# A change to a kernel

A Trainium2 kernel in raw Bass. Each change is traced through the code before it is run; then its result is given, and at the end why.

## The inputs

From the reference program:

~~~python
kernel_name = 'mk_macaron_d2_jaxref_r8_43f048'
~~~

The reference program's inputs, by name, type and shape:

~~~text
L0_attn_x: float32 [4, 512, 256]
L0_attn_Wq: float32 [256, 256]
L0_attn_bq: float32 [256]
L0_attn_Bq: float32 [16, 256]
L0_attn_Aq: float32 [256, 16]
L0_attn_Wk: float32 [256, 256]
L0_attn_bk: float32 [256]
L0_attn_Bk: float32 [16, 256]
L0_attn_Ak: float32 [256, 16]
L0_attn_Wv: float32 [256, 256]
L0_attn_bv: float32 [256]
L0_attn_Bv: float32 [16, 256]
L0_attn_Av: float32 [256, 16]
L0_attn_Wo: float32 [256, 256]
L0_attn_bo: float32 [256]
L0_attn_Bo: float32 [16, 256]
L0_attn_Ao: float32 [256, 16]
L0_ffn_W_base: float32 [256, 256]
L0_ffn_b_base: float32 [256]
L0_ffn_W_router: float32 [8, 256]
L0_ffn_A_w: float32 [8, 8, 256]
L0_ffn_B_w: float32 [8, 256, 8]
L1_attn_wq_down: float32 [256, 96]
L1_attn_q_norm_w: float32 [96]
L1_attn_wq_up: float32 [96, 2048]
L1_attn_wq_rope: float32 [96, 1024]
L1_attn_wkv_down: float32 [256, 64]
L1_attn_kv_norm_w: float32 [64]
L1_attn_wkv_up: float32 [64, 4096]
L1_attn_wk_rope: float32 [256, 64]
L1_attn_wo: float32 [2048, 256]
L1_ffn_gate_weight: float32 [32, 128, 256]
L1_ffn_up_weight: float32 [32, 128, 256]
L1_ffn_down_weight: float32 [32, 256, 128]
L1_ffn_topk_idx: int32 [2048, 4]
L1_ffn_topk_weight: float32 [2048, 4]
~~~

## The kernel

This version passes the check below. Parts that the changes do not touch are left out, as marked.

~~~python
from contextlib import ExitStack
import numpy as np
import concourse.bass as bass
from concourse import mybir
F32 = mybir.dt.float32
BF16 = mybir.dt.bfloat16
I32 = mybir.dt.int32
U32 = mybir.dt.uint32
ALU = mybir.AluOpType
ACT = mybir.ActivationFunctionType
AX = mybir.AxisListType.X
ds = bass.ds
P = 128
B, L, D = 4, 512, 256
TILES = B * L // P
TPB = L // P
KD = D // P
class Link:
    def __init__(self, eng, sem, tick=None):
        self.eng, self.sem, self.base, self.n, self.tick = eng, sem, 0, 0, tick
    def body(self, base):
        self.base, self.n = base, 0
    def __call__(self, ins):
        self.n += 1
        ins.then_inc(self.sem, 1)
        self.eng.wait_ge(self.sem, self.base + self.n)
# ... lines 27 to 38 left out
        link(dve.scalar_tensor_tensor(out=t, in0=y, scalar=-0.5, in1=y, op0=ALU.mult, op1=ALU.mult))
        link(dve.tensor_tensor(t, t, v, ALU.mult))
        link(dve.scalar_tensor_tensor(out=y, in0=t, scalar=1.5, in1=y, op0=ALU.add, op1=ALU.mult))
def row_scales(dve, link, r):
    for t in range(TILES):
        ins = dve.bn_aggr(r.mv[:, 2 * t:2 * t + 2], r.stats[:, 6 * t:6 * t + 6])
# ... lines 45 to 53 left out
        ins = dve.bn_stats(r.stats[:, ds(6 * t, 6)], r.x[:, ds(t * D, D)])
    return ins
class Rows:
    def __init__(self, ctx, nc):
        def sb(n, cols):
            return ctx.enter_context(nc.sbuf_tensor(n, [P, cols], F32))
        self.x, self.stats, self.mv = sb("x", TILES * D), sb("x_stats", 6 * TILES), sb("x_mv", 2 * TILES)
        self.var, self.rstd, self.tmp = sb("x_var", TILES), sb("x_rstd", TILES), sb("x_tmp", TILES)
NE, TOPK, INTER = 32, 4, 128
NC = TILES * TOPK
NBLK = 96
assert NBLK >= B * L * TOPK // P + NE - 1
class Scales:
    def __init__(self, ctx, nc, tag, cols):
        def sb(n, w):
            return ctx.enter_context(nc.sbuf_tensor(f"{tag}_{n}", [P, w], F32))
# ... lines 70 to 78 left out
        ins = dve.bn_aggr(sc.mv[:, 2 * j:2 * j + 2], r.stats[:, 6 * t:6 * t + 6])
# ... lines 80 to 84 left out
def normal_rows(dve, x, b, mv, rstd, first, out, ready):
    for j in range(TPB):
        t = b * TPB + j
        dve.tensor_scalar(out[:, j * D:(j + 1) * D], x[:, t * D:(t + 1) * D], mv[:, 2 * (first + j):2 * (first + j) + 1],
                          rstd[:, first + j:first + j + 1], ALU.subtract, ALU.mult).then_inc(ready, 1)
def split3(pool, step, src, rest, hi, mid, lo, done):
    step(pool.tensor_copy(hi, src))
    step(pool.tensor_tensor(rest, src, hi, ALU.subtract))
    step(pool.tensor_copy(mid, rest))
    pool.tensor_tensor(lo, rest, mid, ALU.subtract).then_inc(done, 1)
def stay_warm(pe, bank, ident, n):
    for _ in range(n):
        pe.matmul(bank[:, 0:P], ident[:, :], ident[:, :], start=True, stop=True, skip_group_check=True)
def scatter(pool, c, slot, rows_dram, row, done):
    pool.indirect_dma_start(out=rows_dram, out_offset=bass.IndirectOffsetOnAxis(ap=slot[:, c:c + 1], axis=0),
                            in_=row, in_offset=None).then_inc(done, 16)
# ... lines 101 to 107 stand in the diff
    Q_PART, K_PART = (0, 0, 1, 1, 0, 2), (0, 1, 0, 1, 2, 0)
    iota8, NREST = iota[:, 0:E], len(rest_loads(None, None))
# ... lines 110 to 113 left out
    PTS = 32
    x = r.x
    TO, NRM, SPLIT, MX = (1, 9, 17, 25), (2, 10, 18, 26), 0, (4, 12, 20, 28)
    F1, F2 = 20, 33
    TX, GM, GAP, GA, GB, TH, LM, LA, ST, SB, SE, XD = 1, (2, 3, 4, 5), 6, 7, 8, 9, 10, 11, {1: 12, 2: 13}, 14, 16, 18
    QSC, QLN, QT, QK, QV = (7, 11), 13, 14, 15, 17
    AT, OP, OA, OST, OSC = 19, 20, 21, 23, (29, 30)
# ... lines 121 to 159 left out
    with ExitStack() as ctx:
        def sb(n, shape, dt=F32):
            return ctx.enter_context(nc.sbuf_tensor(f"a0_{n}", shape, dt))
        def ps(n, cols=512):
            return ctx.enter_context(nc.psum_tensor(f"a0_{n}", [P, cols], F32))
        def sem(n):
            return sem_of(f"a0_{n}")
        QS = ring[:, 0:SLOT].bitcast(BF16)
        KS = ring[:, SLOT:2 * SLOT].bitcast(BF16)
        W, CHUNKS = NE * NC, NE * NC // 512
        free = 2 * SLOT
        def scratch(cols, dt=F32):
            nonlocal free
            t = ring[:, free:free + (cols if dt != BF16 else cols // 2)]
            free += cols if dt != BF16 else cols // 2
# ... lines 175 to 188 stand in the diff
        gap, ex, den, g1, g2 = (sb(n, [P, 4]) for n in ("gap", "ex", "den", "g1", "g2"))
        oh, G = sb("oh", [P, 32]), sb("G", [P, 32])
        hid, hidT = sb("hid", [P, TPB * E * R]), sb("hidT", [E * R + 1, L])
        xn, xT, xd = sb("xn", [P, TPB * D]), sb("xT", [P, KD * L]), sb("xd", [P, TPB * D])
        qf, rest, part = sb("qf", [P, 2 * L]), sb("rest", [P, L]), sb("part", [P, 2 * 3 * L], BF16)
        V = sb("V", [P, 3 * TPB * H * 32])
        Pr = sb("P", [P, 2 * HPG * L])
        mx = [sb(f"mx{i}", [P, 16]) for i in range(2)]
        mrest, mterm, identb = sb("mrest", [P, 16]), sb("mterm", [P, TPB * NR], BF16), sb("identb", [P, P], BF16)
        stripes, blank = Pr[0:3, 0:4 * L].bitcast(BF16)[:, 0:7 * L], Pr[:, 4 * L:8 * L]
        blanked, wiped = sem("blanked"), [sem(f"wiped{i}") for i in range(2)]
# ... lines 200 to 205 stand in the diff
            "dstep", "pstep", "ptick", "u_ready", "u_free", "s_ready", "exp_done", "pv_done", "o_copied", "t_ready",
            "t_free", "w_ready"))
        w_free = [sem(f"w_free{i}") for i in range(2)]
        (fn_ready, main_read, h_copied, gap_ready, ex_ready, h_gated, an_ready, xd_ready, o_read, biased, qf_ready, part_ready,
         mterm_ready, striped, pads_in, max_up, hid_ones) = (sem(n) for n in (
             "fn_ready", "main_read", "h_copied", "gap_ready", "ex_ready", "h_gated", "an_ready", "xd_ready", "o_read",
# ... lines 212 to 221 stand in the diff
            eng.wait_ge(t_ready, t_index[key] + 1)
        def emptied(eng, key):
# ... lines 224 to 232 left out
        def _(pe):
# ... lines 234 to 247 left out
            def side(i, p):
                for key in turn_units(i, p):
# ... lines 250 to 275 left out
                    else:
                        pe.wait_ge(o_copied, key[1] + 1)
# ... lines 278 to 331 left out
            def values(st):
                g, kt = st // 4, st % 4
                if kt == 0:
                    if g >= 1:
                        pe.wait_ge(o_copied, g)
# ... lines 337 to 346 left out
                ins.then_inc(pv_done, 1)
            def count():
                pe.wait_ge(hot_ready, 1)
                for q in range(CHUNKS):
                    c = slice(q * 512, (q + 1) * 512)
                    if q >= 2:
                        pe.wait_ge(drained, q - 1)
                    pe.matmul(psU[q % 2][:, :], oneb, hot[:, c], start=True, stop=True)
                    pe.matmul(psS[q % 2][:, :], lessb, hot[:, c], start=True, stop=True).then_inc(counted, 1)
            def absorb(lo, hi):
                if lo == 0:
                    pe.wait_ge(rest_in, 16 * NREST)
                    pe.wait_ge(drained, CHUNKS)
# ... lines 360 to 365 left out
            pe.wait_ge(first_in, 16 * len(first_loads))
            pe.wait_ge(hid_ones, 1)
            stay_warm(pe, psO, ident, 14)
            for i, p in points:
# ... lines 370 to 381 left out
                    if live(g - 2):
                        score(g - 2, kt, n)
# ... lines 384 to 392 stand in the diff
                    kind = key[0]
                    if kind == "o":
                        continue
                    turned(act, key)
                    if kind == "mx":
                        g = key[1]
                        o = (g // 4 % 2) * SLOT + (g % 4) * HPG * L
                        act.copy(QS[NT:KC, o:o + HPG * L].rearrange("r (c q) -> r c q", q=L),
                                 psT[NT:KC, :].unsqueeze(1).to_broadcast([NR, HPG, L])).then_inc(t_free, 1)
# ... lines 402 to 412 left out
                for key in main_units(i, p):
# ... lines 414 to 418 left out
                    elif kind == "qk":
                        _, b, c = key
                        produced(act, key)
                        if 4 * b + c >= 2:
                            act.wait_ge(part_ready, 4 * b + c - 1)
# ... lines 424 to 428 left out
                    elif kind == "v":
                        _, b, u = key
                        produced(act, key)
                        if b == 0 and u == 0:
                            act.wait_ge(v_padded, 1)
                        if b >= 3:
                            act.wait_ge(pv_done, 16 * (b - 2))
# ... lines 436 to 442 left out
                if i == -2 and p == F1 + GAP:
                    for q in range(CHUNKS):
                        act.wait_ge(counted, q + 1)
                        c = slice(q * 512, (q + 1) * 512)
                        act.copy(counts[:, c], psU[q % 2][:, :])
                        act.copy(cums[:, c], psS[q % 2][:, :]).then_inc(drained, 1)
            for i, p in points:
                g, kt = 4 * i + p // 8, p // 2 % 4
                for c in (2 * (p % 2), 2 * (p % 2) + 1):
                    if live(g - 2):
                        st = 4 * (g - 2) + kt
                        act.wait_ge(s_ready, 4 * st + c + 1)
                        if st >= 2 and c == 0:
                            act.wait_ge(pv_done, st - 1)
# ... lines 457 to 459 left out
                        act.activation(Pr[:, o:o + L], psS[c % 2][:, :], ACT.Exp).then_inc(exp_done, 1)
                if p % 8 == 0 and live(g - 3):
                    act.wait_ge(pv_done, 4 * (g - 2))
                    if g - 3 >= 1:
                        turned(act, ("o", g - 4))
                    act.copy(Osb[:, :], psO[:, :]).then_inc(o_copied, 1)
                side(i, p)
        @block.vector
        def _(dve):
# ... lines 469 to 489 left out
            def gates_end(n, b):
# ... lines 491 to 498 left out
                dve.tensor_tensor(hv, hv, G[:, :].unsqueeze(2).to_broadcast([P, 32, R]), ALU.mult).then_inc(h_gated, 1)
            def normalise(g):
# ... lines 501 to 506 left out
                dve.tensor_tensor(ao.rearrange("p t (a d) -> p t a d", d=HD), o[:, :, :, 0:HD],
                                  rc.unsqueeze(3).to_broadcast([P, TPB, HPG, HD]), ALU.mult).then_inc(t_free, 1)
            def first_rows(b):
                if b == 0:
                    dve.wait_ge(first_in, 16 * len(first_loads))
                    link(row_stats(dve, r, b))
                    batch_scales(dve, link, r, b, sa)
                    normal_rows(dve, x, b, sa.mv, sa.rstd, 0, fxn, fn_ready)
                else:
# ... lines 516 to 522 stand in the diff
                                  iota[:, 0:NE].unsqueeze(2).to_broadcast([P, NE, NC]), ALU.is_equal).then_inc(hot_ready, 1)
            def absorb(lo, hi):
                if lo == 0:
                    dve.wait_ge(rest_in, 16 * NREST)
                    dve.tensor_scalar(bias_qk[:, 0:KD], bias_qk[:, 0:KD], HD ** -0.5, None, ALU.mult)
                for n in range(lo, hi):
                    k, c = ABSORB[n]
# ... lines 530 to 541 stand in the diff
            def bases():
                dve.wait_ge(scanned, 1)
                dve.memset(start[:, 0:1], 0.0)
                link(dve.tensor_copy(start[:, 1:NE], ec(run)[:, 0:NE - 1, NC - 1]))
                link(dve.tensor_tensor(cnt, ec(run)[:, :, NC - 1], start, ALU.subtract))
                link(dve.tensor_scalar(cnti, cnt, float(P - 1), None, ALU.add))
                link(dve.tensor_scalar(cnti, cnti, 7, None, ALU.logical_shift_right))
                link(dve.tensor_copy(nbf, cnti))
                link(dve.tensor_tensor_scan(bend, one[:, 0:1].to_broadcast([P, NE]), nbf, 0.0, ALU.mult, ALU.add))
# ... lines 551 to 557 stand in the diff
                o = (c % 2) * 3 * L
                dve.wait_ge(qf_ready, c + 1)
                if c >= 2:
                    dve.wait_ge(part_saved[c % 2], 16 * (c // 2))
                split3(dve, link, qf[:, (c % 2) * L:(c % 2 + 1) * L], rest[:, :], part[:, o:o + L],
                       part[:, o + L:o + 2 * L], part[:, o + 2 * L:o + 3 * L], part_ready)
            def add(key, b, u):
                produced(dve, key)
                xj = x[:, (b * TPB + 2 * u) * D:(b * TPB + 2 * u + 2) * D]
                return dve.tensor_tensor(xj, bank(key)[:, :], xj, ALU.add).then_inc(free_of(key), 1)
# ... lines 568 to 574 left out
            def side(i, p):
# ... lines 576 to 584 left out
                if i == -2 and p == F1 + TH:
                    dve.wait_ge(rows_in, 16)
# ... lines 587 to 595 left out
                if i == -1 and p == F1 + TH:
                    scan()
# ... lines 598 to 605 stand in the diff
                        turned(dve, (("x", 1, 3, 1), ("q", 3, KD - 1), ("x", 2, 1, 1), ("x", 2, 2, 1))[b])
                    if n == 1:
# ... lines 608 to 610 left out
                for j, step in enumerate(GM):
# ... lines 612 to 636 left out
                if ffn_at(i, p, XD) and ffn_at(i, p, XD)[0] == 2:
                    b = ffn_at(i, p, XD)[1]
                    if b >= 1:
                        dve.wait_ge(placed[(b - 1) % 2], 16 * TPB * TOPK * ((b - 1) // 2 + 1))
# ... lines 641 to 672 left out
            for i, p in points:
                g, kt = 4 * i + p // 8, p // 2 % 4
                for qt in (2 * (p % 2), 2 * (p % 2) + 1):
                    if live(g):
                        n = 16 * g + 4 * kt + qt
                        dve.wait_ge(u_ready, n + 1)
# ... lines 679 to 684 stand in the diff
            pool.memset(blank, 0.0).then_inc(blanked, 1)
            step(pool.memset(stripes, 0.0))
            pool.memset(stripes[:, 3 * L:4 * L], -1.0).then_inc(striped, 1)
            step(pool.memset(V[:, :], 0.0))
            pool.memset(V[:, :].rearrange("p (n c) -> p n c", c=32)[:, :, HD:HD + 1], 1.0).then_inc(v_padded, 1)
            def route(part):
                if part == 0:
                    pool.wait_ge(drained, CHUNKS)
                    pool.wait_ge(scanned, 1)
                    pool.wait_ge(based, 1)
                    step(pool.tensor_tensor(cums, cums, run, ALU.add))
                    step(pool.tensor_tensor(ec(cums), ec(cums), off.unsqueeze(2).to_broadcast([P, NE, NC]), ALU.add))
                elif part == 1:
                    step(pool.tensor_tensor(cums, cums, hot, ALU.mult))
                    n = W
                    while n > NC:
                        n //= 2
                        step(pool.tensor_tensor(cums[:, 0:n], cums[:, 0:n], cums[:, n:2 * n], ALU.add))
                else:
# ... lines 704 to 716 stand in the diff
                    xj = x[:, (b * TPB + j) * D:(b * TPB + j + 1) * D]
                    pool.tensor_tensor(xj, xj, bias_o, ALU.add).then_inc(biased, 1)
                pool.wait_ge(biased, TPB * (b + 1))
            def terms(b, c):
                n, o = 4 * b + c, (c % 2) * 3 * L
                if n == 4:
                    pool.wait_ge(part_ready, 4)
# ... lines 724 to 728 left out
                pool.wait_ge(part_ready, n + 1)
            def rows(b, lo, hi):
# ... lines 731 to 739 left out
                if b < B - 1 or hi == TPB * TOPK:
                    pool.wait_ge(placed[b % 2], 16 * (b // 2 * TPB * TOPK + hi))
            for i in range(0, B + 2):
                b = i + 1
                if i == 0:
                    pool.wait_ge(rest_in, 16 * NREST)
                if i < B:
                    bias(i)
# ... lines 748 to 755 stand in the diff
                if 0 <= i - 2 < B:
                    rows(i - 2, 0, TPB * TOPK)
        @block.sync
        def _(sp):
            for dst, src in first_loads:
                sp.dma_start(dst, src).then_inc(first_in, 16)
# ... lines 762 to 768 stand in the diff
                sp.dma_start(KS[NT + 3 * c:NT + 3 * c + 3, :].rearrange("r (n q) -> r n q", q=HPG * L),
                             stripes[:, (3 - c) * L:(7 - c) * L].unsqueeze(1).to_broadcast([3, n, HPG * L])
# ... lines 771 to 778 left out
            for i in range(-2, B + 2):
                b = i + 1
                if 0 <= b < B:
                    for u in range(2):
                        for which in range(2):
                            sp.wait_ge(part_ready, 4 * b + 2 * u + which + 1)
# ... lines 785 to 791 left out
                        for dst, which, order in ((QS, 0, Q_PART), (KS, 1, K_PART)):
                            for t, c in enumerate(order):
                                o = (b % 2) * SLOT + u * SLOT // 2
                                sp.dma_start(dst[HD * t:HD * t + HD, o:o + SLOT // 2].rearrange("d (h q) -> d h q", q=L),
                                             part_dram[b, which, c, u * P:(u + 1) * P, :].rearrange("(h d) q -> d h q", d=HD)
                                             ).then_inc(terms_in[u], 16)
                if i == 0:
                    sp.wait_ge(owned, 1)
                    sp.dma_start(block_expert[0:1, :], owner[0:NBLK, 0:1]).then_inc(owner_in, 16)
                    sp.wait_ge(zeroed, 1)
                    clear(1, zero)
                if i == 2:
# ... lines 804 to 823 stand in the diff
    GU, DW = weights[:, 0:NE * KD * 2 * INTER], weights[:, NE * KD * 2 * INTER:]
    GRP, NX, NP, NY = 4, 2, 4, 8
    NGRP = NBLK // GRP
    with ExitStack() as ctx:
        def sb(n, shape, dt=F32):
            return ctx.enter_context(nc.sbuf_tensor(f"{tag}_{n}", shape, dt))
        def ps(n):
            return [ctx.enter_context(nc.psum_tensor(f"{tag}_{n}{i}", [P, 512], F32)) for i in range(2)]
        def sem(n):
            return sem_of(f"{tag}_{n}")
# ... lines 834 to 837 left out
        turned, xT_ready, gu_done, sg_ready, hm_ready, h_turned, hT_ready, y_done, y_copied, added = (
            sem(n) for n in ("turned", "xT_ready", "gu_done", "sg_ready", "hm_ready",
                             "h_turned", "hT_ready", "y_done", "y_copied", "added"))
        made, kept = sem("made"), latent.kept if latent is not None else None
        block_in = [sem(f"block_in{i}") for i in range(NX)]
        saved = [sem(f"saved{i}") for i in range(NY)]
        picked = [sem(f"picked{i}") for i in range(NP)]
        @block.sync
        def _(sp):
            def load(g):
# ... lines 848 to 850 left out
                sp.dma_start(xg[:, o:o + GRP * D].rearrange("p (j d) -> p j d", d=D),
                             rows_dram[g * GRP * P:(g + 1) * GRP * P, :].rearrange("(j p) d -> p j d", p=P)
# ... lines 853 to 858 stand in the diff
                for dst, src in latent.loads:
                    sp.dma_start(dst, src).then_inc(latent.loaded, 16)
            for g in range(NX, NGRP):
                load(g)
            for n in range(NY):
                sp.wait_ge(saved[n], 16 * (NBLK // NY))
            if result is not None:
                out, written = result
                for t in range(TILES + NP):
                    if t >= NP:
                        sp.wait_ge(added, (t - NP + 1) * TOPK)
                    if t < TILES:
                        sp.dma_start(pk[t % NP], picked_rows(out_dram, t)).then_inc(picked[t % NP], 16)
                    if t >= NP:
                        sp.dma_start(out[:, t - NP, :], x[:, (t - NP) * D:(t - NP + 1) * D]).then_inc(written, 16)
# ... lines 874 to 880 stand in the diff
        @block.scalar
        def _(act):
            for b in range(NBLK + 3):
                if b < NBLK:
# ... lines 885 to 900 left out
            if latent is not None:
# ... lines 902 to 909 left out
                act.copy(la.identb[:, :], ident[:, :]).then_inc(kept, 1)
                act.copy(la.mask[:, :], la.maskf[:, :]).then_inc(kept, 1)
        @block.vector
        def _(dve):
            for b in range(NBLK + 1):
                if b < NBLK:
# ... lines 916 to 918 left out
                    dve.tensor_tensor(hm[:, (b % 2) * P:(b % 2 + 1) * P], psG[b % 2][:, P:2 * P],
                                      sg[:, (b % 2) * P:(b % 2 + 1) * P], ALU.mult).then_inc(hm_ready, 1)
# ... lines 921 to 926 left out
            for t in range(TILES if result is not None else 0):
                xt = x[:, t * D:(t + 1) * D]
                dve.wait_ge(picked[t % NP], 16 * (t // NP + 1))
                for c in range(t * TOPK, (t + 1) * TOPK):
                    if c % TOPK:
                        dve.wait_ge(added, c)
                    dve.scalar_tensor_tensor(out=xt, in0=pk[t % NP][:, c % TOPK * D:(c % TOPK + 1) * D], scalar=half_weight[:, c:c + 1],
                                             in1=xt, op0=ALU.mult, op1=ALU.add).then_inc(added, 1)
        @block.tensor
        def _(pe):
# ... lines 937 to 940 left out
            for b in range(-1, NBLK + 2):
# ... lines 942 to 964 left out
                if 0 <= m < NBLK:
# ... lines 966 to 968 left out
                    pe.transpose(psH[m % 2][:, 0:P], hm[:, (m % 2) * P:(m % 2 + 1) * P], ident[:, :]).then_inc(h_turned, 1)
# ... lines 970 to 977 left out
            if latent is not None:
                la = latent
                pe.wait_ge(la.loaded, 16 * len(la.loads))
                pe.wait_ge(y_copied, NBLK)
# ... lines 982 to 996 left out
class Latent:
    def __init__(self, ctx, nc):
        def sb(n, shape, dt=F32):
            return ctx.enter_context(nc.sbuf_tensor(f"la_{n}", shape, dt))
# ... lines 1001 to 1012 left out
def latent_stage(nc, block, sem_of, stored, r, ident, la, slot, rows_dram, placed, spare, picks, half_weight, out_dram, reloads, experts_in):
    AT = {3: 0, 2: 512, 0: 896, 1: 1024}
    BANKS = ((3,), (2, 0), (1,))
# ... lines 1016 to 1024 left out
    STORES = {9: (0, 2), 10: (2, 3), 11: (3, 6), 12: (6, 9), 13: (9, 12), 14: (12, 14), 15: (14, 16)}
# ... lines 1026 to 1039 left out
    for S in range(STEPS):
# ... lines 1041 to 1045 left out
    with ExitStack() as ctx:
        def sb(n, shape, dt=F32):
            return ctx.enter_context(nc.sbuf_tensor(f"a1_{n}", shape, dt))
        def sem(n):
            return sem_of(f"a1_{n}")
        pk = [picks[:, i * TOPK * D:(i + 1) * TOPK * D] for i in range(NP)]
        added, picked = sem("added"), [sem(f"picked{i}") for i in range(NP)]
# ... lines 1053 to 1073 left out
        psO = ctx.enter_context(nc.psum_tensor("a1_psO", [P, 512], F32))
        (dstep, pstep, u_ready, u_free, xn_ready, ss_ready, kv_ready, kn_ready, q_part, q_ready, a_done, nb_ready,
         exp_done, quotient, turned, pT_ready, v_done, o_copied, out_done, ptick, xd_ready) = (sem(n) for n in (
# ... lines 1077 to 1083 left out
        def _(pe):
# ... lines 1085 to 1087 left out
            def side(key):
# ... lines 1089 to 1109 left out
                else:
                    pe.wait_ge(o_copied, PAIRS * (b + 1))
# ... lines 1112 to 1203 left out
        def _(act):
# ... lines 1205 to 1226 left out
            for S in range(STEPS):
# ... lines 1228 to 1237 left out
                if S >= 3 and S % 2:
# ... lines 1239 to 1242 left out
                    act.copy(oT[g % RING], psO[:, :]).then_inc(o_copied, 1)
# ... lines 1244 to 1252 left out
        def _(pool):
# ... lines 1254 to 1275 left out
            for h in range(STEPS):
                S = h - 2
                b, s = S // H1, S % H1
                if h < HEADS:
                    if S >= 1 and 1 <= (S - 1) // H1 and (S - 1) % H1 in STORES:
                        bb, hi = (S - 1) // H1 - 1, STORES[(S - 1) % H1][1]
                        pool.wait_ge(placed[bb % 2], 16 * (bb // 2 * TPB * TOPK + hi))
                    pool.wait_ge(q_part, h + 1)
                    qh, rows = q[h % 4], slice(64 * (h % 2), 64 * (h % 2) + 64)
                    pool.tensor_tensor(qh[rows, :], qh[rows, :], t2[rows, (h // 2 % 2) * L:(h // 2 % 2 + 1) * L],
                                       ALU.add).then_inc(q_ready, 1)
# ... lines 1287 to 1293 left out
            for n in range(2):
                pool.wait_ge(placed[n], 16 * TPB * TOPK * (B // 2))
        @block.sync
        def _(sp):
            for t in range(TILES):
                if t >= NP:
                    sp.wait_ge(added, (t - NP + 1) * TOPK)
                sp.dma_start(pk[t % NP], picked_rows(out_dram, t)).then_inc(picked[t % NP], 16)
            (first, first_src), (low, low_src), (high, high_src) = reloads
            sp.wait_ge(added, TILES * TOPK)
            sp.dma_start(first, first_src).then_inc(experts_in, 16)
# ... lines 1305 to 1307 left out
            sp.dma_start(high, high_src).then_inc(experts_in, 16)
            sp.wait_ge(out_done, 2)
            sp.dma_start(low, low_src).then_inc(experts_in, 16)
        @block.vector
        def _(dve):
            link = Link(dve, dstep)
            def add_rows(t):
                xt = x[:, t * D:(t + 1) * D]
                dve.wait_ge(picked[t % NP], 16 * (t // NP + 1))
                for c in range(t * TOPK, (t + 1) * TOPK):
                    if c % TOPK:
                        dve.wait_ge(added, c)
                    dve.scalar_tensor_tensor(out=xt, in0=pk[t % NP][:, c % TOPK * D:(c % TOPK + 1) * D], scalar=half_weight[:, c:c + 1],
                                             in1=xt, op0=ALU.mult, op1=ALU.add).then_inc(added, 1)
            def first_rows(b):
                dve.wait_ge(added, (b + 1) * TPB * TOPK)
# ... lines 1324 to 1361 left out
            def divide(s, k):
                dve.wait_ge(exp_done, NBK * s + k + 1)
                lo, hi = min(BANKS[k]), max(BANKS[k]) + 1
# ... lines 1365 to 1377 left out
            def expert_rows(b, lo, hi):
                for j in range(lo, hi):
                    t = b * TPB + j
                    dve.tensor_scalar(xd[:, j * D:(j + 1) * D], x[:, t * D:(t + 1) * D], mv[:, 2 * j:2 * j + 1],
                                      rstd[:, j:j + 1], ALU.subtract, ALU.mult).then_inc(xd_ready, 1)
# ... lines 1383 to 1389 left out
            for S in range(HEADS):
# ... lines 1391 to 1405 left out
                if b >= 1:
                    if s in O_AT:
# ... lines 1408 to 1410 left out
                        ins = dve.tensor_tensor(x[:, t * D:(t + 1) * D], psU[:, 0:D], x[:, t * D:(t + 1) * D],
                                                ALU.add).then_inc(u_free, 1)
# ... lines 1413 to 1417 left out
                    if s == XD_AT:
                        if b >= 2:
                            dve.wait_ge(placed[(b - 2) % 2], 16 * TPB * TOPK * ((b - 2) // 2 + 1))
                        expert_rows(b - 1, 0, TPB)
            b = B - 1
            dve.wait_ge(placed[(b - 1) % 2], 16 * TPB * TOPK * ((b - 1) // 2 + 1))
# ... lines 1424 to 1476 left out
def attention_layout(a):
    g = lambda n: np.asarray(a["L0_attn_" + n])
    w = np.stack([g("W" + c).T.reshape(KD, P, D) for c in "qkvo"], 1)
    return {"at_w": w.transpose(2, 0, 1, 3).reshape(P, -1), "at_lora_b": np.concatenate([g("B" + c) for c in "qkvo"], 1),
            "at_lora_a": np.concatenate([g("A" + c).T for c in "qkvo"], 1),
            "at_bias_qk": np.concatenate([g("bq").reshape(KD, P), g("bk").reshape(KD, P)]).T,
            "at_bias_v": g("bv").reshape(KD, P).T, "at_bias_o": np.broadcast_to(g("bo")[None], (P, D))}
def moe_layout(a):
    g = lambda n: np.asarray(a["L1_ffn_" + n])
    half = lambda w: w.transpose(2, 0, 1).reshape(KD, P, NE, INTER)
    gu = np.concatenate([half(g("gate_weight")), half(g("up_weight"))], 3).transpose(1, 2, 0, 3).reshape(P, -1)
    cols = lambda t: t.reshape(TILES, P, TOPK).transpose(1, 0, 2).reshape(P, NC)
    return {"mo_w": np.concatenate([gu, g("down_weight").transpose(2, 0, 1).reshape(INTER, -1)], 1),
# ... lines 1490 to 1504 stand in the diff
            return ctx.enter_context(nc.sbuf_tensor(n, shape, dt))
# ... lines 1506 to 1512 stand in the diff
        experts_in, latent_in, latent_kept, written, dest_in = (sem(n) for n in (
            "experts_in", "latent_in", "latent_kept", "written", "dest_in"))
        placed = [[sem(f"m{m}_placed{i}") for i in range(2)] for m in (1, 2)]
        stored = [sem(f"m{m}_stored") for m in (1, 2)]
        half = arena.shape[1] // 6
        load = lambda c: (arena[:, c * half:(c + 1) * half], a["mo_w"][:, c * half:(c + 1) * half])
        early, middle, late = [load(4), load(5)], [load(0), load(2)], [load(1), load(3)]
        tiles_of = lambda lo, hi: (r.x[:, lo * TPB * D:hi * TPB * D].rearrange("p (t d) -> p t d", d=D),
                                   a["x"].rearrange("b (t p) d -> p (b t) d", p=P)[:, lo * TPB:hi * TPB, :])
        xv = out.rearrange("b (t p) d -> p (b t) d", p=P)
        block = ctx.enter_context(nc.Block())
        with ExitStack() as c:
            fs = lambda n, shape, dt=F32: c.enter_context(nc.sbuf_tensor(n, shape, dt))
            wmain, wlora = fs("wmain", [P, a["ff_main"].shape[1]]), fs("wlora", [65, D])
            aw = fs("aw", [P, a["at_w"].shape[1]])
# ... lines 1528 to 1538 stand in the diff
                    (bv[:, :], a["at_bias_v"]), (bo[:, :], a["at_bias_o"]), (weight[:, :], a["mo_weight"])])
        moe = lambda tag, placed, stored, loads, latent, result: moe_stage(
            nc, block, sem, tag, r, ident, arena[:, :], (experts_in, 16 * loads), slot, weight, block_expert, rows_dram, placed, stored,
            outs_dram, dest, dest_in, latent, result)
        with ExitStack() as c:
# ... lines 1544 to 1547 left out
            latent_stage(nc, block, sem, stored[1], r, ident, la, slot, rows_dram, placed[1], arena[:, 4 * half:],
# ... lines 1549 to 1564 left out
~~~

## The check

Each version is built for the chip and then run in the instruction-level simulator with its race detector on. The run must end, and the outputs must be finite and agree with the reference within bounds. A version can fail by a data race, a semaphore race, a deadlock, NaN or inf, wrong values, a read of memory that it has not written, or a refusal by the build. The simulator fills memory that was never written with NaN and refuses most reads of bytes that still belong to an earlier tile. The race detector takes semaphore waits and drains, with what follows from them, as order. Queue order serves between TensorE's matmuls and transposes, except in the row-tile case below; on another engine it does not order a compute instruction's write after an earlier compute instruction's read, whatever the distance. It also counts as data races, when nothing orders them, two engines on one PSUM bank and 32-partition quadrant, reads included; two matmuls from different row tiles of one tiling mode into one bank and quadrant; and two Pool instructions in which different Q7 cores both read or both write the same 16 partitions, the cores being counted from each operand's start partition. A wait on an engine's compute instruction covers its earlier compute instructions. Most reads of SBUF or PSUM bytes last written under another tensor's name are refused, padding included.

## Change 1, to the kernel above

~~~diff
--- before.py
+++ after.py
@@ -101,7 +101,7 @@
 H, HD, HPG = 16, 16, 4
 GROUPS = B * H // HPG
 def first_layer(nc, block, sem_of, stored, r, ident, ring, wt, wmain, wlora, iota, bias_qk, bias_v, bias_o, part_dram, slot, rows_dram,
-                placed, early, middle, late, experts_in, weight, block_expert, dest, dest_in, table_dram, spare, first_loads,
+                placed, early, middle, late, experts_in, weight, block_expert, dest, dest_in, spare, first_loads,
                 route_loads, row_loads, rest_loads):
     E, R = 8, 8
     NM = D + E + E * R
@@ -175,14 +175,12 @@
             return t if dt == F32 else t.bitcast(dt)
         counts, cums, run, hot = scratch(W), scratch(W), scratch(W), scratch(W, BF16)
         lessb, oneb, one, idxf0 = scratch(P, BF16), scratch(P, BF16), scratch(1), scratch(NC)
-        lowi, highi = scratch(NC, I32), scratch(NC, I32)
         start, cnt, nbf, bend, off = (scratch(NE) for _ in range(5))
         cnti, past, owners, owner = scratch(NE, I32), scratch(NE), scratch(1), scratch(1, I32)
         assert free <= 3 * SLOT
-        zero, place = run, dest[:, 0:NC]
+        zero = run
         lora_b, lora_a = (ring[0:16, SLOT // 2 + i * 4 * D:SLOT // 2 + (i + 1) * 4 * D] for i in range(2))
         upper, idx = ring[:, 8 * D:8 * D + P], ring[:, 8 * D + P:8 * D + P + NC].bitcast(I32)
-        number = sb("number", [P, NC], I32)
         ec = lambda t: t.rearrange("p (e c) -> p e c", c=NC)
         fxT = sb("fxT", [P, TPB * D])
         top, topi, idxf = sb("top", [P, 32]), sb("topi", [P, 32], U32), sb("idxf", [P, 32])
@@ -200,6 +198,15 @@
         Osb, AO, rec = sb("Osb", [P, L]), sb("AO", [P, TPB * D]), sb("rec", [P, 16])
         sa, s2, sd = (Scales(ctx, nc, f"a0_s{n}", TPB) for n in ("a", "2", "d"))
         AOT, fxn = xT, xn
+        QUARTERS, HC = 4, NC // 4
+        hot_at = [V[:, 0:2560], Pr[:, 0:2560], V[:, 2560:5120]]
+        hots = lambda q: hot_at[q % 3].bitcast(BF16)
+        low_hot = lambda q: hots(q)[:, 0:HC * P]
+        row_hot = lambda q: hots(q)[:, HC * P:HC * (P + NBLK)]
+        col_hot = lambda q: hots(q)[:, HC * (P + NBLK):HC * (P + 2 * NBLK)]
+        spares, low, high = qf[:, 0:NBLK], qf[:, 2 * P:2 * P + NC], qf[:, 3 * P:3 * P + NC]
+        lowi, highi = qf[:, 4 * P:4 * P + NC].bitcast(I32), qf[:, 5 * P:5 * P + NC].bitcast(I32)
+        empty = qf[:, 6 * P:6 * P + NBLK]
         psU, psS, psW = ([ps(f"ps{n}{i}") for i in range(2)] for n in "USW")
         psO, psT = ps("psO"), ps("psT")
         (dstep, pstep, ptick, u_ready, u_free, s_ready, exp_done, pv_done, o_copied, t_ready, t_free, w_ready) = (sem(n) for n in (
@@ -212,10 +219,10 @@
              "biased", "qf_ready", "part_ready", "mterm_ready", "striped", "pads_in", "max_up", "hid_ones"))
         part_saved, terms_in = ([sem(f"{n}{i}") for i in range(2)] for n in ("part_saved", "terms_in"))
         (first_in, route_in, rest_in, v_padded, hot_ready, counted, drained, scanned, based, absorbed, kept, zeroed,
-         owned, owner_in, rows_in, slots_ready, place_ready, table_clear, entered) = (sem(n) for n in ("first_in", "route_in", "rest_in", "v_padded", "hot_ready", "counted", "drained",
+         owned, owner_in, rows_in, slots_ready, halves_ready, spare_in, hots_ready, inverted) = (sem(n) for n in ("first_in", "route_in", "rest_in", "v_padded", "hot_ready", "counted", "drained",
                                          "scanned", "based", "absorbed", "kept", "zeroed",
-                                         "owned", "owner_in", "rows_in", "slots_ready", "place_ready",
-                                         "table_clear", "entered"))
+                                         "owned", "owner_in", "rows_in", "slots_ready", "halves_ready",
+                                         "spare_in", "hots_ready", "inverted"))
         ABSORB = [(k, c) for c in range(4) for k in range(KD)]
         ab_bank = lambda n: (psU + psS)[n % 4][:, 0:D]
         def turned(eng, key):
@@ -384,9 +391,17 @@
                 if p % 2 == 0 and live((4 * (g - 2) + kt - 1) // 4):
                     values(4 * (g - 2) + kt - 1)
                 side(i, p)
+            pe.wait_ge(o_copied, GROUPS)
+            for q in range(QUARTERS):
+                pe.wait_ge(hots_ready, q + 1)
+                for c in range(HC):
+                    for n, right in enumerate((row_hot(q), col_hot(q))):
+                        ins = pe.matmul(psO[:, 0:NBLK], low_hot(q)[:, c * P:(c + 1) * P], right[:, c * NBLK:(c + 1) * NBLK],
+                                        start=(q == 0 and c == 0 and n == 0), stop=(q == QUARTERS - 1 and c == HC - 1 and n == 1))
+                ins.then_inc(inverted, 1)
         @block.scalar
         def _(act):
-            for dst, src in route_loads(idx, upper, number[:, :]):
+            for dst, src in route_loads(idx, upper):
                 act.dma_start(dst, src).then_inc(route_in, 16)
             def side(i, p):
                 for key in turn_units(i, p):
@@ -516,7 +531,7 @@
                     turned(dve, ("q", b - 1, KD - 1))
                     normal_rows(dve, x, b, r.mv, r.rstd, b * TPB, fxn, fn_ready)
             def one_hot():
-                dve.wait_ge(route_in, 16 * 4)
+                dve.wait_ge(route_in, 16 * 3)
                 link(dve.tensor_copy(idxf0, idx))
                 dve.tensor_scalar(lessb, upper, -1.0, None, ALU.add)
                 dve.tensor_tensor(ec(hot), idxf0.unsqueeze(1).to_broadcast([P, NE, NC]),
@@ -530,12 +545,34 @@
                     dve.wait_ge(absorbed, n + 1)
                     w = wt[:, (k * 4 + c) * D:(k * 4 + c + 1) * D]
                     dve.scalar_tensor_tensor(out=w, in0=ab_bank(n), scalar=0.5, in1=w, op0=ALU.mult, op1=ALU.add).then_inc(kept, 1)
-            def places():
+            def halves():
                 dve.wait_ge(slots_ready, 1)
+                dve.wait_ge(part_ready, 4 * B)
                 dve.tensor_scalar(lowi, slot[:, :], P - 1, None, ALU.bitwise_and)
                 link(dve.tensor_scalar(highi, slot[:, :], 7, None, ALU.logical_shift_right))
-                dve.scalar_tensor_tensor(out=place, in0=lowi, scalar=float(NBLK), in1=highi, op0=ALU.mult,
-                                         op1=ALU.add).then_inc(place_ready, 1)
+                dve.tensor_copy(low, lowi)
+                dve.tensor_copy(high, highi).then_inc(halves_ready, 1)
+            def low_ones(q):
+                dve.wait_ge(halves_ready, 1)
+                dve.wait_ge(pv_done, 4 * GROUPS)
+                if q >= 3:
+                    dve.wait_ge(inverted, q - 2)
+                c = slice(q * HC, (q + 1) * HC)
+                dve.tensor_tensor(low_hot(q).rearrange("p (c n) -> p c n", n=P), iota[:, 0:P].unsqueeze(1).to_broadcast([P, HC, P]),
+                                  low[:, c].unsqueeze(2).to_broadcast([P, HC, P]), ALU.is_equal)
+            def high_ones(q):
+                c = slice(q * HC, (q + 1) * HC)
+                link(dve.tensor_tensor(row_hot(q).rearrange("p (c n) -> p c n", n=NBLK),
+                                       iota[:, 0:NBLK].unsqueeze(1).to_broadcast([P, HC, NBLK]),
+                                       high[:, c].unsqueeze(2).to_broadcast([P, HC, NBLK]), ALU.is_equal))
+                link(dve.tensor_tensor(col_hot(q).rearrange("p (c n) -> p c n", n=NBLK), row_hot(q).rearrange("p (c n) -> p c n", n=NBLK),
+                                       iota[:, 1 + q * HC:1 + (q + 1) * HC].unsqueeze(2).to_broadcast([P, HC, NBLK]), ALU.mult))
+                dve.tensor_scalar(row_hot(q), row_hot(q), iota[:, P + 1:P + 2], None, ALU.mult).then_inc(hots_ready, 1)
+            def invert():
+                dve.wait_ge(spare_in, 16)
+                dve.wait_ge(inverted, QUARTERS)
+                link(dve.scalar_tensor_tensor(out=empty, in0=psO[:, 0:NBLK], scalar=0.0, in1=spares, op0=ALU.is_equal, op1=ALU.mult))
+                dve.tensor_tensor(dest[:, :], psO[:, 0:NBLK], empty, ALU.add).then_inc(dest_in, 1)
             def scan():
                 dve.wait_ge(drained, CHUNKS)
                 dve.tensor_tensor_scan(run, one[:, 0:1].to_broadcast([P, W]), counts, 0.0, ALU.mult, ALU.add).then_inc(scanned, 1)
@@ -551,7 +588,7 @@
                 link(dve.tensor_tensor(off, bend, nbf, ALU.subtract))
                 dve.scalar_tensor_tensor(out=off, in0=off, scalar=float(P), in1=start, op0=ALU.mult,
                                          op1=ALU.subtract).then_inc(based, 1)
-                link(dve.tensor_scalar(past, bend, iota[:, NBLK:NBLK + 1], None, ALU.is_le))
+                link(dve.tensor_scalar(past, bend, iota[:, P:P + 1], None, ALU.is_le))
                 link(dve.tensor_reduce(owners, past, AX, ALU.add))
                 dve.tensor_scalar(owner, owners, float(NE - 1), None, ALU.min).then_inc(owned, 1)
             def terms(c):
@@ -598,8 +635,13 @@
                 if i == 0 and p == 0:
                     dve.tensor_scalar(weight[:, :], weight[:, :], 0.5, None, ALU.mult)
                     bases()
-                if i == 1 and p == 3:
-                    places()
+                if i == B and p == 0:
+                    halves()
+                if i == B and p == OP:
+                    low_ones(0)
+                    high_ones(0)
+                if i == B + 1 and p == F2 - PTS + 1:
+                    low_ones(1)
                 if ffn_at(i, p, 0) and ffn_at(i, p, 0) != (1, 1):
                     n, b = ffn_at(i, p, 0)
                     if n == 2:
@@ -679,6 +721,11 @@
                         dve.tensor_reduce(mx[g % 2][:, 4 * kt + qt:4 * kt + qt + 1], psU[n % 2][:, :], AX, ALU.max
                                           ).then_inc(u_free, 1)
                 side(i, p)
+            high_ones(1)
+            for q in range(2, QUARTERS):
+                low_ones(q)
+                high_ones(q)
+            invert()
         @block.gpsimd
         def _(pool):
             step = Link(pool, pstep, ptick)
@@ -704,13 +751,6 @@
                     pool.tensor_copy(slot[:, :], cums[:, 0:NC]).then_inc(slots_ready, 1)
                     pool.wait_ge(slots_ready, 1)
                     pool.memset(zero, 0.0).then_inc(zeroed, 1)
-            def entry(lo, hi):
-                if lo == 0:
-                    pool.wait_ge(table_clear, 16)
-                    pool.wait_ge(place_ready, 1)
-                for c in range(lo, hi):
-                    scatter(pool, c, place, table_dram, number[:, c:c + 1], entered)
-                pool.wait_ge(entered, 16 * hi)
             def bias(b):
                 pool.wait_ge(an_ready, TPB * (b + 1))
                 for j in range(TPB):
@@ -748,8 +788,6 @@
                 if i == 0:
                     for part_of in range(3):
                         route(part_of)
-                if 1 <= i <= 3:
-                    entry((0, 22, 43)[i - 1], (22, 43, 64)[i - 1])
                 if b < B:
                     for c in range(4):
                         terms(b, c)
@@ -762,7 +800,6 @@
             sp.dma_start(*row_loads).then_inc(rows_in, 16)
             for dst, src in rest_loads(lora_b, lora_a):
                 sp.dma_start(dst, src).then_inc(rest_in, 16)
-            sp.dma_start(table_dram.rearrange("(p n) o -> p (n o)", p=P), spare).then_inc(table_clear, 16)
             sp.wait_ge(striped, 1)
             n = KS.shape[1] // (HPG * L)
             for c in range(HPG):
@@ -804,20 +841,19 @@
                     for n in range(2):
                         sp.wait_ge(wiped[n], 16 * 6)
                     sp.wait_ge(owner_in, 16)
-                    sp.wait_ge(place_ready, 1)
                     for dst, src in early:
                         sp.dma_start(dst, src).then_inc(experts_in, 16)
                 if i == B - 1:
+                    sp.wait_ge(part_ready, 4 * B)
+                    sp.dma_start(spares, spare).then_inc(spare_in, 16)
                     sp.wait_ge(s_ready, 16 * 4 * (B - 1))
                     for dst, src in middle:
                         sp.dma_start(dst, src).then_inc(experts_in, 16)
-            sp.wait_ge(entered, 16 * NC)
-            sp.dma_start(dest[:, :], table_dram.rearrange("(p n) o -> p (n o)", p=P)).then_inc(dest_in, 16)
             sp.wait_ge(s_ready, 16 * 4 * B)
             for dst, src in late:
                 sp.dma_start(dst, src).then_inc(experts_in, 16)
 def picked_rows(out_dram, t):
-    return out_dram[t * P * TOPK:(t + 1) * P * TOPK, :].rearrange("(p k) d -> p (k d)", k=TOPK)
+    return out_dram[1:1 + P * NC, :].rearrange("(p c) d -> p (c d)", c=NC)[:, t * TOPK * D:(t + 1) * TOPK * D]
 def moe_stage(nc, block, sem_of, tag, r, ident, weights, weights_in, slot, half_weight, block_expert, rows_dram, placed, stored,
               out_dram, dest, dest_in, latent, result):
     x = r.x
@@ -853,6 +889,7 @@
                              ).then_inc(block_in[g % NX], 16)
             for h in range(2):
                 sp.wait_ge(placed[h], 16 * TPB * TOPK * B // 2)
+            sp.wait_ge(dest_in, 1)
             for g in range(NX):
                 load(g)
             if latent is not None:
@@ -874,7 +911,7 @@
                 sp.wait_ge(written, 16 * TILES)
         @block.gpsimd
         def _(pool):
-            pool.wait_ge(dest_in, 16)
+            pool.wait_ge(dest_in, 1)
             for b in range(NBLK):
                 pool.wait_ge(y_copied, b + 1)
                 scatter(pool, b, dest, out_dram, ys[:, (b % NY) * D:(b % NY + 1) * D], saved[b % NY])
@@ -1490,15 +1527,13 @@
             "mo_idx": cols(g("topk_idx")), "mo_weight": cols(g("topk_weight"))}
 def constants():
     f = np.float32
-    return {"c_ident": np.eye(P, dtype=f), "c_iota": np.concatenate([np.broadcast_to(np.arange(NBLK, dtype=f)[None], (P, NBLK)), np.arange(P, dtype=f)[:, None]], 1),
+    p = np.arange(P, dtype=f)[:, None]
+    return {"c_ident": np.eye(P, dtype=f), "c_iota": np.concatenate([np.broadcast_to(np.arange(P, dtype=f)[None], (P, P)), p, NC * p], 1),
             "c_upper": np.triu(np.ones((P, P), f), 1),
-            "c_number": (P * TOPK * (np.arange(NC) // TOPK) + np.arange(NC) % TOPK)[None].astype(np.int32)
-                        + TOPK * np.arange(P, dtype=np.int32)[:, None],
-            "c_spare": (P * NC + np.arange(P * NBLK) % (P * (NBLK - NC))).astype(np.int32).reshape(P, NBLK)}
+            "c_spare": P * NC + 1 + p + P * (np.arange(NBLK, dtype=f) % (NBLK - NC - 1))[None]}
 def program(nc, a, out):
     part_dram = nc.dram_tensor("part_dram", (B, 2, 3, D, L), BF16, kind="Internal").ap()
     rows_dram = nc.dram_tensor("rows_dram", (NBLK * P, D), F32, kind="Internal").ap()
-    table_dram = nc.dram_tensor("table_dram", (P * NBLK, 1), I32, kind="Internal").ap()
     outs_dram = nc.dram_tensor("outs_dram", (NBLK * P, D), F32, kind="Internal").ap()
     with ExitStack() as ctx:
         def sb(n, shape, dt=F32):
@@ -1506,7 +1541,7 @@
         def sem(n):
             return ctx.enter_context(nc.semaphore(n))
         r = Rows(ctx, nc)
-        ident, iota = sb("ident", [P, P]), sb("iota", [P, NBLK + 1])
+        ident, iota = sb("ident", [P, P]), sb("iota", [P, P + 2])
         slot, dest = sb("slot", [P, NC], I32), sb("dest", [P, NBLK], I32)
         block_expert, weight = sb("block_expert", [1, NBLK], I32), sb("weight", [P, NC])
         arena = sb("arena", [P, NE * (KD * 2 * INTER + D)])
@@ -1528,11 +1563,10 @@
             bqk, bv, bo = fs("bqk", [P, 4]), fs("bv", [P, KD]), fs("bo", [P, D])
             first_layer(
                 nc, block, sem, stored[0], r, ident, arena, aw, wmain, wlora, iota, bqk, bv, bo[:, :], part_dram, slot, rows_dram, placed[0],
-                early, middle, late, experts_in, weight, block_expert, dest, dest_in, table_dram, a["c_spare"], [
+                early, middle, late, experts_in, weight, block_expert, dest, dest_in, a["c_spare"], [
                     tiles_of(0, 1), (wmain[:, :], a["ff_main"]), (wlora[64:65, :], a["ff_bias"]),
                     (wlora[0:64, :], a["ff_lora"]), (ident[:, :], a["c_ident"])],
-                lambda idx, upper, number: [(idx, a["mo_idx"]), (iota[:, :], a["c_iota"]), (upper, a["c_upper"]),
-                                            (number, a["c_number"])],
+                lambda idx, upper: [(idx, a["mo_idx"]), (iota[:, :], a["c_iota"]), (upper, a["c_upper"])],
                 tiles_of(1, B),
                 lambda lora_b, lora_a: [
                     (lora_b, a["at_lora_b"]), (lora_a, a["at_lora_a"]), (aw[:, :], a["at_w"]), (bqk[:, :], a["at_bias_qk"]),
~~~

### Trace

1. The diff, in order.
 - The parameter `table_dram` goes.
 - Scratch `lowi, highi`, `place` and the SBUF tensor `number` go.
 - Views are added in V, Pr and qf: `hot_at`, `low_hot`, `row_hot`, `col_hot`, `spares`, `low`, `high`, `lowi`, `highi`, `empty`.
 - Semaphores: `place_ready, table_clear, entered` out; `halves_ready, spare_in, hots_ready, inverted` in.
 - PE gains 128 matmuls into psO after its loop.
 - Route loads drop from 4 to 3, and the wait becomes `16 * 3`.
 - `places` becomes `halves`, `low_ones`, `high_ones`, `invert`. `past` uses `iota[:, P:P+1]`.
 - DVE calls sit at (B,0), (B,OP), (B+1,2) and after the loop.
 - Pool `entry` goes.
 - SP drops the table clear, the `place_ready` wait and the dest load; it gains the spares load.
 - `picked_rows` changes. The MoE SP and Pool wait `dest_in` 1. `c_iota` and `c_spare` change.

2. Arithmetic of the inverse. HC = 64//4 = 16. For token partition p and column c, lhsT is the one-hot of `slot & 127` and the right sides are the one-hot of `slot >> 7`, scaled by iota[:, P+1] = 64p or by iota column 1+c. For q=0 the columns are 1..16, for q=3 49..64. psO[low, high] becomes 64p + c + 1. In bf16, 64p has at most seven significant bits and 1..64 are exact; PSUM sums in fp32. `picked_rows` reads row 1 + 64p + c, tile t taking c = 4t..4t+3, the order used by `half_weight[:, c:c+1]`. The values agree.

3. Empty places. psO is 0 there and every real entry is at least 1, so `is_equal` 0 times `spares` adds the spare. Spares reach 8192+1+127+128*30 = 12160, below 12288 rows. Could two scatters hit one spare row? Blocks j and j+31 can. Scatter j+31 waits `y_copied` j+32. The scatters rotate over eight `saved` semaphores and eight ys buffers; the Act wait that frees a buffer is in left-out lines. In the old table, p*96+j modulo 4096 likewise repeated rows between blocks about 32 or 64 apart, so the distance is practically unchanged. Within one scatter the 128 spares differ by p, so the Trainium skill's rule on unique indices in one indirect DMA holds.

4. Bounds and types. Each `hot_at` piece has 2560 fp32 = 5120 bf16 = 2048 + 1536 + 1536. V has 3*4*16*32 = 6144 columns and Pr 4096, so 0:2560 and 2560:5120 fit. qf has 1024 columns; its pieces are 0:96, 256:320, 384:448, 512:576, 640:704 and 768:864, all disjoint. Matmul operands are both bf16, the output is 96 fp32 columns. `invert` has one PSUM input per instruction, and dest is int32 in SBUF. The operands are legal.

5. Who still uses V and Pr when `low_ones(0)` writes? It waits `pv_done` 4*16 = 64. PE does values(st) for st = 0..63 with one increment each; values(63) comes at 4*(g-2)+kt = 64, g=18, which is i=4, p=16. Act's Exp writes precede these reads through `exp_done`, and its V writes precede the value matmuls. Every former reader is covered.

6. Can that wait block? DVE stands at (4,21). PE needs to finish (4,16). Its values wait `o_copied`, from Act at (4,8) for group 14, and exponentials of earlier points. Act's wait on ("o", 13) is a turn by PE from before. Nothing printed at or before (4,16) needs DVE past (4,21). The side units in left-out lines are unchanged and follow the same point order. It closes as far as the printed lines reach.

7. Buffer reuse: q=0 V low, q=1 Pr, q=2 V middle, q=3 V low. `low_ones(3)` waits `inverted` 1, raised by the last matmul of quarter 0. The Trainium skill's tensor engine page has matmuls completing in program order, so all 32 of quarter 0 are done. PE reaches quarter 0 after its loop. DVE inside the loop makes only quarter 0 and the low part of quarter 1, with no wait on `inverted`. Afterwards it does high(1), low(2), high(2), then waits. PE needs only `hots_ready` 1 by then, so there is no cycle.

8. Same-engine order in `high_ones`. The first compare is linked, the product into col_hot is linked, then row_hot is scaled in place with exact overlap. `hots_ready` sits on that last instruction and covers the earlier low_hot write. Point (5,2) must exist: F2 + XD = 51 lies at (5,19) for the last batch, so the walk passes it.

9. qf. Is anybody reading it when `halves` writes? DVE makes parts 0..3 of `part_ready`, Pool waits for 4 and makes 4..15. The wait for 16 covers every split3 read of qf. SP waits the same 16 before loading `spares`, in columns that DVE does not write. `lowi` and `highi` are covered by the link on `highi` before the copies; `low_ones` waits `halves_ready`. `invert` waits `spare_in` 16. The deadlock question closes too: SP has already waited up to part 16 for its batch 3 stores at i=2.

10. psO. Act's last read is group 15 at (4,16), making `o_copied` 16 = GROUPS, for which PE waits. `start` is true only at q=0, c=0, n=0. By the Trainium skill's PSUM page it clears the bits of the whole bank on the quadrants written. No other group is open there in the printed lines, so the remaining 127 matmuls overwrite nothing and add. DVE reads after `inverted` 4, with PE silent in that bank.

11. Next stage over freed memory. Could a MoE tensor take the bytes of psO, V or qf before `invert` finishes? SP now waits `dest_in` 1 before `load(0)`, and block data feeds the transposes. `dest_in` is on the final DVE instruction, after all hot reads by PE. Pool waits it as well before reading dest. In both MoE stages the value is already or becomes 1, and no increment of 16 is left. Closed by that added line.

12. Removed wait: `place_ready` before `early`. These loads cover arena columns 16384..24575, the scratch. lowi and highi now live in qf. Remaining scratch readers: DVE one_hot, scan and bases closed by `owned`, PE's count matmuls by `counted`, `drained` and `scanned` ahead of `owned`, Pool's route by `zeroed`, the clearing DMAs that read `zero` by `wiped` 96, owner by `owner_in`. Nothing needs the old wait. Pool's removed `entry` had only its own waits on `table_clear`, `place_ready` and `entered`, all gone together; its other work waits `an_ready`, part and row semaphores.

13. route_in: three loads, wait 48. iota has 130 columns, matching `c_iota` (128+1+1); `past` reads column 128 = p. Whether a left-out line names another route count or the old iota column is not visible. The permanent iota grows by 132 bytes per partition while `number` frees 256 in the first layer. The later stages' total cannot be formed.

14. Weighing. No printed line yields a fault. The riskiest access is the quarter data written over V and Pr, closed by `dve.wait_ge(pv_done, 4 * GROUPS)` and, for reuse, `dve.wait_ge(inverted, q - 2)`; the stage boundary is closed by SP's `dest_in` wait. What remains is the small growth of iota and the left-out lines. The forecast is a pass.

Verdict before the run: it passes the check (chance of passing: 82 in 100).

### Result

The version passed the check. It also gave the right result on a Trainium2 chip.

## Why change 1 passed

A near version failed with a data race:

~~~text
RaceCondition: Single-core race (core 0)
WRITE(m1_xg) without proper synchronization with prior op READ(a0_V) which is PE instruction #1394, but this WRITE is only synchronized with PE instructions through #1329. The current op is SDMA packets on HWDGE queue of SP (qSPDynamicHW) engines 0,1,2,3,4,5,6,7,8,9,10,11,12,13,14,15 (#149 on engine 0).
Prior Instruction I-2376 :  PE Matmult wait:S[a0_hots_ready]>=3 out=[dt.float32@a0_psO_set:[[512, 128], [1, 96]]] in=[dt.bfloat16@a0_V_set+7168:[[12288, 128], [1, 96]], dt.bfloat16@a0_V_set+5120:[[12288, 128], [1, 128]]] start_tensor_calc=False stop_tensor_calc=False tile_size=(128, 128) tile_position=(0, 0) 
[cut]
~~~

From that version to this one:

~~~diff
--- before.py
+++ after.py
@@ -890,4 +890,5 @@
             for h in range(2):
                 sp.wait_ge(placed[h], 16 * TPB * TOPK * B // 2)
+            sp.wait_ge(dest_in, 1)
             for g in range(NX):
                 load(g)
~~~

The weak place is the stage boundary. The last hot views lie in `V` and are read by matmuls issued after the PE loop, while the next stage's `xg` can occupy those bytes. The first-stage `placed` counts show that row scatters landed; they say nothing about those matmuls.

The near version shows this. Its message names WRITE(m1_xg), an SP-queue DMA, against READ(a0_V) by a matmul waiting `hots_ready` >= 3. Offset 5120 bf16 is fp32 column 2560 and 7168 is 5120 + 2048: quarter 2's `low_hot` and `row_hot` in `V[:, 2560:5120]`. The write was ordered with PE only through #1329, and the read is #1394.

The one added line, `sp.wait_ge(dest_in, 1)` before `load(g)`, closes it. `dest_in` is raised by the last instruction of `invert`, which follows `dve.wait_ge(inverted, QUARTERS)`. `inverted` reaches 4 only on the final matmul, and such a wait covers PE's earlier instructions, as the check's rules say and as the tensor engine page's in-order matmul completion supports. The Pool wait on `dest_in` did not hold back SP's loads.

The trace in hindsight. The forecast was right. Step 11 decided it: it asked whether a MoE tensor could take the bytes of `V` early and found the added wait, which the near run confirms. Step 6 is false in "DVE stands at (4,21)" and in "past (4,21)": `OP` is 20, so the point is (4,20). That is still after (4,16), so its conclusion stands. Step 8's "F2 + XD = 51 lies at (5,19) for the last batch" leans on the left-out `ffn_at` and point list. Steps 3, 6, 12 and 13 also leave something to unseen lines: the ys buffer wait, side units, some scratch readers, the iota columns. The pass settles those doubts for the check, and the correct run on the chip agrees.

To carry over. When work is added at the tail of a stage over memory that the next stage reuses, check that each queue making the first writes there, the DMA-issuing one included, waits on something that follows the last tail read; waits on another result of the old stage do not cover it.
